# Regrouping the vector engine's per-expert gate-score products over the slots of an attention iteration

A Trainium2 kernel in raw Bass, reviewed for correctness before it was run.

## The reference

~~~python
import numpy as np
import jax
import jax.numpy as jnp
def _softmax(x, axis=-1):
    return jax.nn.softmax(x, axis=axis)
def _gelu(x):
    return jax.nn.gelu(x, approximate=True)
def _silu(x):
    return jax.nn.silu(x)
def _sigmoid(x):
    return jax.nn.sigmoid(x)
def _layernorm(x, axis=-1, eps=1e-05):
    m = jnp.mean(x, axis=axis, keepdims=True)
    v = jnp.var(x, axis=axis, keepdims=True)
    return (x - m) / jnp.sqrt(v + eps)
def _scatter_add(tgt, idx, src, axis=0):
    return tgt.at[idx].add(src)
def _segment_sum(src, seg, n):
    return jax.ops.segment_sum(src, seg, n)
kernel_name = 'mk_xattn_ffn_d1_seqx_r4_0defcc'
def setup_inputs(seed: int=0):
    np.random.seed(seed)
    _w = jnp.asarray
    def _rec_inputs():
        import jax
        import jax.numpy as jnp
        _rk = jax.random.key(seed)
        x = 7.22e-05 + 1 * jax.random.normal(jax.random.fold_in(_rk, 1), (64, 128, 256), jnp.float32)
        _lenS = 128 - jax.random.randint(jax.random.fold_in(_rk, 7), (64,), 0, max(1, 128 // 4) + 1, jnp.int32)
        _lenS2 = 128 - jax.random.randint(jax.random.fold_in(_rk, 8), (64,), 0, max(1, 128 // 4) + 1, jnp.int32)
        _ctx_768P = jax.random.normal(jax.random.fold_in(_rk, 11), (64, 16, 192), jnp.float32)
        _ctx_768c = jax.random.dirichlet(jax.random.fold_in(_rk, 511), 0.3 * jnp.ones((16,), jnp.float32), (64, 128))
        _ctx_768t = jnp.einsum('bsk,bkd->bsd', _ctx_768c, _ctx_768P)
        _ctx_768t = _ctx_768t * jax.lax.rsqrt(jnp.mean(jnp.square(_ctx_768t)) + 1e-12) * 0.953939
        ctx_768 = -0.000191848 + 0.999787 * (_ctx_768t + 0.3 * jax.random.normal(jax.random.fold_in(_rk, 611), (64, 128, 192), jnp.float32))
        return (x, ctx_768)
    x, ctx_768 = _rec_inputs()
    def _L0_xattn_setup():
        import jax, jax.numpy as jnp
        import numpy as np
        HEADS = 16
        DIM_HEAD = 64
        QUERY_DIM = 256
        CONTEXT_DIM = 192
        INNER = HEADS * DIM_HEAD
        SCALE = DIM_HEAD ** (-0.5)
        key = jax.random.key(seed)
        ks = jax.random.split(key, 7)
        B, Sq, Skv = (4, 512, 512)
        x = jax.random.normal(ks[0], (B, Sq, QUERY_DIM), dtype=jnp.float32)
        context = jax.random.normal(ks[1], (B, Skv, CONTEXT_DIM), dtype=jnp.float32)
        w_q = jax.random.normal(ks[2], (QUERY_DIM, INNER), dtype=jnp.float32) / np.sqrt(QUERY_DIM)
        w_k = jax.random.normal(ks[3], (CONTEXT_DIM, INNER), dtype=jnp.float32) / np.sqrt(CONTEXT_DIM)
        w_v = jax.random.normal(ks[4], (CONTEXT_DIM, INNER), dtype=jnp.float32) / np.sqrt(CONTEXT_DIM)
        w_o = jax.random.normal(ks[5], (INNER, QUERY_DIM), dtype=jnp.float32) / np.sqrt(INNER)
        b_o = jax.random.normal(ks[6], (QUERY_DIM,), dtype=jnp.float32) * 0.02
        return {'x': x, 'context': context, 'w_q': w_q, 'w_k': w_k, 'w_v': w_v, 'w_o': w_o, 'b_o': b_o}
    _L0_xattn_all = _L0_xattn_setup()
    _L0_xattn_in = {k: v for k, v in _L0_xattn_all.items() if k in ('w_q', 'w_k', 'w_v', 'w_o', 'b_o')}
    del _L0_xattn_all
    def _L0_ffn_setup():
        import jax, jax.numpy as jnp
        import numpy as np
        B, T, D, H, E = (4, 512, 256, 512, 8)
        TOP_K = int(E * 0.25)
        key = jax.random.key(seed)
        ks = jax.random.split(key, 6)
        x = jax.random.normal(ks[0], (B, T, D), dtype=jnp.float32)
        gate = jax.random.normal(ks[1], (D, E), dtype=jnp.float32)
        W1 = jax.random.normal(ks[2], (E, D, H), dtype=jnp.float32) * D ** (-0.5)
        b1 = jnp.zeros((E, H), dtype=jnp.float32)
        W2 = jax.random.normal(ks[3], (E, H, D), dtype=jnp.float32) * H ** (-0.5)
        b2 = jnp.zeros((E, D), dtype=jnp.float32)
        return {'x': x, 'gate': gate, 'W1': W1, 'b1': b1, 'W2': W2, 'b2': b2}
    _L0_ffn_all = _L0_ffn_setup()
    _L0_ffn_in = {k: v for k, v in _L0_ffn_all.items() if k in ('gate', 'W1', 'b1', 'W2', 'b2')}
    del _L0_ffn_all
    return {'x': x, 'ctx_768': ctx_768, 'L0_xattn_w_q': _L0_xattn_in['w_q'], 'L0_xattn_w_k': _L0_xattn_in['w_k'], 'L0_xattn_w_v': _L0_xattn_in['w_v'], 'L0_xattn_w_o': _L0_xattn_in['w_o'], 'L0_xattn_b_o': _L0_xattn_in['b_o'], 'L0_ffn_gate': _L0_ffn_in['gate'], 'L0_ffn_W1': _L0_ffn_in['W1'], 'L0_ffn_b1': _L0_ffn_in['b1'], 'L0_ffn_W2': _L0_ffn_in['W2'], 'L0_ffn_b2': _L0_ffn_in['b2']}
def reference(x, ctx_768, L0_xattn_w_q, L0_xattn_w_k, L0_xattn_w_v, L0_xattn_w_o, L0_xattn_b_o, L0_ffn_gate, L0_ffn_W1, L0_ffn_b1, L0_ffn_W2, L0_ffn_b2):
    import jax
    import jax.numpy as jnp
    def _L0_xattn_ref(x, context, w_q, w_k, w_v, w_o, b_o):
        import jax, jax.numpy as jnp
        import numpy as np
        HEADS = 16
        DIM_HEAD = 64
        QUERY_DIM = 256
        CONTEXT_DIM = 192
        INNER = HEADS * DIM_HEAD
        SCALE = DIM_HEAD ** (-0.5)
        B, Sq, _ = x.shape
        Skv = context.shape[1]
        q = (x @ w_q).reshape(B, Sq, HEADS, DIM_HEAD).transpose(0, 2, 1, 3)
        k = (context @ w_k).reshape(B, Skv, HEADS, DIM_HEAD).transpose(0, 2, 1, 3)
        v = (context @ w_v).reshape(B, Skv, HEADS, DIM_HEAD).transpose(0, 2, 1, 3)
        sim = jnp.einsum('bhid,bhjd->bhij', q, k) * SCALE
        attn = jax.nn.softmax(sim, axis=-1)
        out = jnp.einsum('bhij,bhjd->bhid', attn, v)
        out = out.transpose(0, 2, 1, 3).reshape(B, Sq, INNER)
        return out @ w_o + b_o
    def _L0_ffn_ref(x, gate, W1, b1, W2, b2):
        import jax, jax.numpy as jnp
        import numpy as np
        B, T, D, H, E = (4, 512, 256, 512, 8)
        TOP_K = int(E * 0.25)
        raw_gate = jax.nn.softmax(jnp.einsum('btd,de->bte', x, gate), axis=-1)
        topk_scores, topk_idx = jax.lax.top_k(raw_gate, TOP_K)
        mask = jax.nn.one_hot(topk_idx, E, dtype=raw_gate.dtype).sum(axis=-2)
        gate_topk = mask * raw_gate
        gate_topk = gate_topk / jnp.maximum(gate_topk.sum(axis=-1, keepdims=True), 1e-12)
        h = jax.nn.relu(jnp.einsum('btd,edh->beth', x, W1) + b1[None, :, None, :])
        expert_out = jnp.einsum('beth,ehd->betd', h, W2) + b2[None, :, None, :]
        out = jnp.einsum('bte,betd->btd', gate_topk, expert_out)
        return out
    x = x + _L0_xattn_ref(_layernorm(x, axis=-1), ctx_768, L0_xattn_w_q, L0_xattn_w_k, L0_xattn_w_v, L0_xattn_w_o, L0_xattn_b_o)
    x = x + _L0_ffn_ref(_layernorm(x, axis=-1), L0_ffn_gate, L0_ffn_W1, L0_ffn_b1, L0_ffn_W2, L0_ffn_b2)
    return x
_drawn_inputs = setup_inputs
def setup_inputs(seed=0):
    import zlib
    import numpy as np
    out = dict(_drawn_inputs(seed))
    spreads = {'L0_ffn_b1': (0.0, 0.1), 'L0_ffn_b2': (0.0, 0.1)}
    factors = {}
    for name, (base, spread) in spreads.items():
        noise = np.random.default_rng([zlib.crc32(name.encode()), seed]).standard_normal(out[name].shape)
        drawn = base * np.exp(spread * noise) if base else spread * noise
        out[name] = jnp.asarray(drawn.astype(out[name].dtype))
    for name, factor in factors.items():
        out[name] = (out[name] * factor).astype(out[name].dtype)
    return out
~~~

## The kernel before

This version passed the check below.

Parts that the change does not touch are left out, as marked.

~~~python
from contextlib import ExitStack
import numpy as np
import concourse.bass as bass
from concourse import mybir
F32, F32R, I32, BF16 = mybir.dt.float32, mybir.dt.float32r, mybir.dt.int32, mybir.dt.bfloat16
ALU = mybir.AluOpType
ACT = mybir.ActivationFunctionType
AX = mybir.AxisListType
P = 128
HEAD = 64
EPS_LN = 1e-5
GUARD = 1e-12
TOP = 2
BIG = float(1 << 17)
PREV, CUR, NEXT = "prev", "cur", "next"
BOTH, FROM0 = "both", "from0"
class Signal:
    def __init__(self, sem, events, pairs):
        self.sem, self.events, self.pairs = sem, events, pairs
    def present(self, it):
        last = {PREV: self.pairs, CUR: self.pairs - 1, NEXT: self.pairs - 2, BOTH: self.pairs, FROM0: self.pairs}
        first = {PREV: 1, CUR: 0, NEXT: -1, BOTH: -1, FROM0: 0}
# ... lines 23 to 39 left out
def program(nc, x, x_t, ctx, w_all, w_ot, b_o, b_oc, gate, gate_t, w12, b1, b2, out):
    tokens, D = x.shape
    C = ctx.shape[0]
    INNER = w_all.shape[2]
    HEADS = INNER // HEAD
    E = gate.shape[1]
    PAIRS = tokens // (2 * P)
    HALF = HEADS // 2
    CHUNKS = INNER // P
    SCALE = HEAD ** -0.5
    DC = D // P
    HC = b1.shape[1] // E
    H = HC * P
    TILE = 2 * P
    REGION = tokens + TILE
    TILES = (TOP * tokens + E * (TILE - 1)) // TILE
    EARLY = ((PAIRS - 2) * TOP * TILE - E * (TILE - 1)) // TILE
    LATE_TILES = TILES - EARLY
    SPARES = E - 1
    WIDE = D + E
    ROW = D + 1 + E
    assert C == P + HEAD and D == 2 * P and HEADS == 16 and PAIRS >= 4
    lists = nc.dram_tensor("lists", ((E + 1) * REGION, ROW), F32, kind="Internal").ap()
    QUARTERS, QUARTER = 4, 512
    HOME = QUARTERS * 2 * QUARTER
    halves = nc.dram_tensor("halves", (E * QUARTERS, P, 2, QUARTER), F32, kind="Internal").ap()
    assert DC * H == HC * D == 2 * QUARTER and E * QUARTERS == PAIRS
    ln_rows = nc.dram_tensor("ln_rows", (P, 2, 2), F32, kind="Internal").ap()
    A_SLOTS = [
# ... lines 69 to 77 left out
    A_SLOTS_LAST = A_SLOTS[:4] + [[], [("v10", CUR)], [("v11", CUR)], [("f0", BOTH)]]
    OUT_SLOTS = [
# ... lines 80 to 88 left out
    OUT_SLOTS_LAST = OUT_SLOTS[:4] + [[], [], [("v10", CUR)], [("v11", CUR), ("f0", BOTH)]]
    A_EVENTS = [e for slot in A_SLOTS for e in slot]
    A_BANKS = 4
    BANK_OF = {"q10": 0, "k10": 1, "o0": 2, "k11": 3, "q11": 0, "o1": 1, "v10": 2, "v11": 3,
               "q00": 0, "k00": 1, "q01": 2, "k01": 3, "v00": 1, "f0": 0, "v01": 2}
    HI_EVENTS = [e for e in A_EVENTS if e[0][0] in "qk"]
    DONE_EVENTS = [e for e in A_EVENTS if e[0][0] not in "qk"]
    UNITS = [(f"u{n}", CUR) for n in range(8)]
    LATE = [("u6", PREV), ("u7", PREV)] + [(f"u{n}", CUR) for n in range(6)]
    NEAR = [("u7", PREV)] + [(f"u{n}", CUR) for n in range(7)]
    VALUES = {1: ("w3", PREV), 3: ("w0", CUR), 5: ("w1", CUR), 7: ("w2", CUR)}
    LAST = {0: ("w2", PREV), 2: ("w3", PREV), 4: ("w0", CUR), 6: ("w1", CUR)}
    ex = ExitStack()
    with ex:
        def sem(name):
            return ex.enter_context(nc.semaphore(name))
        def signal(name, events):
            return Signal(sem(name), events, PAIRS)
        psum = [ex.enter_context(nc.psum_tensor(f"bank_{n}", [P, 512], F32))
                for n in ("a0", "a1", "a2", "a3", "s0", "s1", "t", "v")]
        bank_a, bank_s, bank_t, bank_v = psum[0:4], psum[4:6], psum[6], psum[7]
        def sb_in(stack):
            return lambda name, shape, dt=F32: stack.enter_context(nc.sbuf_tensor(name, shape, dt))
# ... lines 112 to 116 left out
        RAWS = 5
        UNIT = 1024
        STEPS = 4
        SPARE = STEPS * 2 * ROW - 2 * UNIT
        TOKENS = 4 * WIDE
# ... lines 122 to 127 left out
        with ExitStack() as a:
# ... lines 129 to 143 left out
            WORK, HOMES = 10 * UNIT, E * HOME
# ... lines 145 to 240 left out
            WEIGHTS = [(wq[0][:, c, :], wq[1][:, c, :]) for c in range(DC)]
# ... lines 242 to 245 left out
            NW = len(WEIGHTS)
            Q_READY, K_READY, V_READY = DC, DC + 2, DC + 4
            WHEN = {(-1, 3): (0, Q_READY), (-1, 5): (Q_READY, V_READY), (0, 4): (V_READY, NW)}
# ... lines 249 to 278 left out
            STATIC = 4 * STEPS
            LOOPED = TILES // STEPS * STEPS
            FIRST = EARLY // STEPS * STEPS - STEPS
# ... lines 282 to 306 left out
            RESULTS = UNIT + STEPS * 2 * ROW
# ... lines 308 to 324 left out
            T_EARLY, T_ENDS, T_ALL = 23, 24, 48
            bank_at = {name: a_bank(name) for name in ("o0", "o1", "f0")}
            PLACES_AT = 5
# ... lines 328 to 667 left out
                            act.wait_ge(q_in, (it + 1) * 16)
                            if not isinstance(it, int) or it > 0:
                                act.wait_ge(q_out, it * 16)
                            act.activation(q_both[:, 0:QUARTER].bitcast(F32R), q_raw, ACT.Copy).then_inc(q_hi, 1)
                        if isinstance(it, int) and (it, n) == (-1, 2):
                            act.wait_ge(gate_made, 2)
                            act.activation(gate_hl[:, :, 0, :], gate_c[:, :, :], ACT.Copy).then_inc(gate_high, 1)
                        if isinstance(it, int) and (it, n) == (0, 5):
                            wait(act, a_done, it, "o1")
                            act.activation(wo[0][:, :, D:], wo_gate[:, :, :], ACT.Copy).then_inc(gate_high, 1)
                        if n in VALUES and has(it, VALUES[n][1]):
                            hi_out(it, VALUES[n][0])
                act.dma_start(gate_sb[:, :, :], gate.rearrange("(c p) e -> p c e", p=P)).then_inc(gate_in, 16)
                act.dma_start(bo_col[:, :], b_oc).then_inc(gate_in, 16)
                iterations(act, body)
                def load_tile(j, u):
                    row = act.value_load(row_of[0:1, bass.ds(j, 1)], min_val=0,
                                         max_val=E * REGION + (SPARES - 1) * TILE)
                    act.dma_start(xs[:, u, :, :], lists[bass.ds(row, TILE), :].rearrange("(b p) d -> p b d", p=P)
                                  ).then_inc(x_tile[u], 16)
                def x_part(j, u):
                    act.wait_ge(x_full, j + 1)
                    act.activation(xst[0][:, u % 2, :, :], bank_x(j, u)[:, :].rearrange("p (c t) -> p c t", c=DC),
                                   ACT.Copy).then_inc(x_hi, 1)
                def set_weights(j, u):
                    e = act.value_load(weights_of[0:1, bass.ds(j, 1)], min_val=0, max_val=(E - 1) * HOME)
                    loads = act.value_load(loads_of[0:1, bass.ds(j, 1)], min_val=1, max_val=E)
                    act.wait_ge(at_home, loads)
                    act.activation(wst[u % 2][:, :, :, :], homes[:, bass.ds(e, 2 * DC * H)].rearrange(
                        "p (c s h) -> p c s h", c=DC, s=2), ACT.Copy)
                    act.activation(bst[:, u % 2, :], b1t[:, bass.ds(e // (HOME // HC), HC)], ACT.Copy).then_inc(w_set, 1)
                def weigh(j, u):
                    if isinstance(j, int) and j == 0:
                        act.wait_ge(q_out, 16 * PAIRS)
                    act.wait_ge(tagged, j + 1)
                    act.wait_ge(y_full, j + 1)
                    landed_from(act, j, u)
                    for b in range(2):
                        last = act.activation(ysum[:, u, b, :], bank_y[u % 2][:, b * D:(b + 1) * D], ACT.Copy,
                                              scale=tag[:, u, b:b + 1])
                    last.then_inc(y_scaled, 1)
                def h_part(j, u, half):
                    act.wait_ge(h_relu, 2 * j + 1 + half)
                    at = slice(half * HC // 2, (half + 1) * HC // 2)
                    act.activation(hidt[0][:, u % 2, at, :], hid[:, u % 2, at, :],
                                   ACT.Copy).then_inc(h_hi, 1)
                copy_t(PAIRS, "u6", 6)
                wait(act, a_full, PAIRS - 1, "v11")
                copy_t(PAIRS, "u7", 7)
                x_part(0, 0)
                act.wait_ge(table, T_EARLY)
                act.wait_ge(bias_in[0], 16)
                hi_out(PAIRS, "w3")
                set_weights(0, 0)
                x_part(1, 1)
                act.wait_ge(tagged, 1)
                load_tile(STEPS, 0)
                set_weights(1, 1)
                def tile_body(j0, count):
                    for u in range(count):
                        j = j0 + u
                        if (not isinstance(j, int) or j > 1) and present(j + STEPS - 1):
                            act.wait_ge(tagged, j)
                            load_tile(j + STEPS - 1, (u + STEPS - 1) % STEPS)
                        h_part(j, u, 0)
                        h_part(j, u, 1)
                        if not isinstance(j, int) or j > 0:
                            weigh(j - 1, (u - 1) % STEPS)
                        if present(j + 2):
                            x_part(j + 2, (u + 2) % STEPS)
                            set_weights(j + 2, (u + 2) % STEPS)
                        if isinstance(j, int) and j == 1:
                            numerators(PAIRS, g_last)
                def all_landed():
                    act.wait_ge(sent, 64 * PAIRS + 16)
                    act.wait_ge(padded, 16 * E)
                    act.wait_ge(spares_no, 16)
                tiles(act, tile_body, all_landed)
                weigh(TILES - 1, (TILES - 1) % STEPS)
            @block.vector
            def _(dve):
                def prepare(first, last):
                    for n in range(first, last):
                        dve.wait_ge(w_hi, n + 1)
                        hi, lo = WEIGHTS[n]
                        raw = raw_of(n, hi)
                        if lo is None:
                            raw, hi = raw[HEAD:P], hi[HEAD:P]
                            lo = hi
                        dve.tensor_tensor(lo, raw, hi.bitcast(F32), ALU.subtract).then_inc(w_lo, 1)
                done, routes = dve_step.sem, route_step.sem
                steps = (ln1_step.sem, dve_step.sem)
                def after_step(it, name):
                    wait(dve, dve_step, it, name)
                def lowest(it, n):
                    wait(dve, s_full, it, f"u{n}")
                    dve.tensor_reduce(low[:, n % 4, :], bank_s[n % 2][:, :].rearrange("p (h k) -> p h k", h=4),
                                      AX.X, ALU.min).then_inc(s_low.sem, 1)
                def inverse(it, name, n):
                    wait(dve, s_exp, it - 1 if n == 7 else it, name)
                    dve.reciprocal(inv[:, n % 4, :], total[:, n % 4, :]).then_inc(s_inv.sem, 1)
                def second_part(it, name):
                    src = a_bank(name)
                    kind, k = name[0], int(name[-1])
                    wait(dve, a_full, it, name)
                    if kind == "v":
                        last = dve.tensor_copy(vv[:, int(name[1]), k, :], src[:, :])
                    elif kind == "o" and isinstance(it, int) and it == 0:
                        last = dve.tensor_copy(wo_gate[:, :, :],
                                               src[:, 0:CHUNKS * E].rearrange("p (c e) -> p c e", c=CHUNKS))
                    elif kind == "o":
                        wait(dve, pool_step, it - 1, "xres")
                        if k == 0:
                            dve.wait_ge(x1_out, it * 16)
                        last = dve.tensor_tensor(x1[:, k, :], src[:, 0:WIDE], xres[:, k, :], ALU.add)
                    else:
                        if has(it, PREV):
                            base = run[:, :].rearrange("p (o e) -> p o e", o=1).to_broadcast([P, 2, E])
                            dve.tensor_tensor(p_pos[:, :, :], src[:, 0:2 * E].rearrange("p (b e) -> p b e", b=2),
                                              base, ALU.add).then_inc(routes, 1)
                            wait(dve, route_step, it, "p_pos")
                            last = dve.tensor_tensor(run[:, :], src[:, 2 * E:3 * E], run[:, :], ALU.add)
                        if has(it, NEXT) and by_products(it):
                            dve.tensor_reduce(x_two[:, :, :], src[:, 4 * E:8 * E].rearrange("p (b s e) -> p b e s", b=2, s=2),
                                              AX.X, ALU.add).then_inc(x_twice, 1)
                            dve.wait_ge(x_twice, it + 2)
                            wait(dve, pool_step, it, "x_gate")
                            for b in range(2):
                                last = dve.tensor_scalar(x_gate[:, b, :], x_two[:, b, :], shifted[:, 0, b:b + 1],
                                                         mean_var[:, 0, b, 1:2], ALU.mult, ALU.mult)
                    last.then_inc(a_done.sem, 1)
                def low_out(it, name):
                    if isinstance(it, int) and it == 0 and name == "w0":
                        dve.wait_ge(w_lo, NW)
                    wait(dve, v_hi, it - 1 if name == "w2" else it, name)
                    g, b = int(name[1]) // 2, int(name[1]) % 2
                    dve.tensor_tensor(ot[1][:, b, 4 * g:4 * g + 4, :], bank_v[:, :].rearrange("p (c q) -> p c q", c=4),
                                      ot[0][:, b, 4 * g:4 * g + 4, :].bitcast(F32), ALU.subtract).then_inc(v_lo.sem, 1)
                def statistics(k, src):
                    for b in range(2):
                        dve.bn_stats(stats[:, k, b, :], src[:, b, 0:D]).then_inc(steps[k], 1)
                def aggregate(it, k):
                    for b in range(2):
                        last = dve.bn_aggr(mean_var[:, k, b, :], stats[:, k, b, :])
                    last.then_inc(steps[k], 1)
                def normalise(it, src, dst):
                    wait(dve, pool_step, it, "rstd2")
                    for b in range(2):
                        last = dve.tensor_scalar(dst[b], src[:, b, 0:D], mean_var[:, 1, b, 0:1], rstd[:, 1, b:b + 1],
                                                 ALU.subtract, ALU.mult)
                    last.then_inc(done, 1)
                def of_tokens(it, k):
                    if isinstance(it, int) and it == -1:
                        rows_wide = bank_s[1][:, 2 * k * P:(2 * k + 2) * P].rearrange("p (b t) -> p b t", b=2)
                    else:
                        rows_wide = ln_all[:, :, :, k].rearrange("p t b -> p b t")
                    return rows_wide.rearrange("p (o b) t -> p o b t", o=1).to_broadcast([P, DC, 2, P])
                def normalise_turned(it):
                    dve.wait_ge(xt_in, (it + 2) * 16)
                    if isinstance(it, int) and it == -1:
                        dve.wait_ge(ln_first, 1)
                    else:
                        dve.wait_ge(ln_in, it * 16 + 16)
                    dve.tensor_tensor(xraw[:, :, :, :], xraw[:, :, :, :], of_tokens(it, 0), ALU.subtract).then_inc(xn_step.sem, 1)
                    wait(dve, xn_step, it, "centred")
                    dve.tensor_tensor(xraw[:, :, :, :], xraw[:, :, :, :], of_tokens(it, 1), ALU.mult).then_inc(xn_step.sem, 1)
                def low_of_tokens(it):
                    wait(dve, xa_hi, it, "x")
                    dve.tensor_tensor(xt[1][:, 0:DC, :], xraw.rearrange("p c b t -> p c (b t)"),
                                      xt[0][:, 0:DC, :].bitcast(F32), ALU.subtract).then_inc(xa_lo.sem, 1)
                def gate_max(it):
                    wait(dve, a_done, it, "o1")
                    dve.tensor_reduce(g_neg[:, :], x1[:, :, D:], AX.X, ALU.max, negate=True).then_inc(done, 1)
                def gate_from(it):
                    after_step(it, "g_neg")
                    wait(dve, pool_step, it, "rstd2")
                    dve.tensor_tensor(g_from[:, :], g_neg[:, :], rstd[:, 1, :], ALU.mult).then_inc(done, 1)
                def rows_of(it):
                    gate_from(it)
                    dve.wait_ge(sent, (it - 1) * 64 + 16)
                    normalise(it, x1, [rows[:, b, 0:D] for b in range(2)])
                def x_scores(it, first, many):
                    if first == 0 and isinstance(it, int) and it == 1:
                        dve.wait_ge(gate_b_made, 1)
                    elif first == 0:
                        dve.wait_ge(x_taken, it - 1)
                    if first == 11:
                        dve.wait_ge(x_begun, it)
                    for k in range(first, first + many):
                        b, e = k // E, k % E
                        last = dve.scalar_tensor_tensor(junk[:, k % 11, :], xin[:, b, :], 1.0, gate_b[:, e, :],
                                                        ALU.mult, ALU.mult, accum_out=x_two[:, b, e:e + 1])
                    if first == 0:
                        last.then_inc(x_begun, 1)
                    if first + many == 2 * E:
                        last.then_inc(x_twice, 1)
                def gate_parts():
                    dve.wait_ge(gate_mean, 1)
                    dve.tensor_tensor(gate_c[:, :, :], gate_sb[:, :, :], bank_v[:, 0:E].rearrange("p (o e) -> p o e", o=1)
                                      .to_broadcast([P, DC, E]), ALU.add).then_inc(gate_made, 1)
                X_SCORES = {1: (0, 5), 2: (5, 6), 3: (11, 3), 5: (14, 2)}
                def gate_low():
                    dve.wait_ge(gate_high, 1)
                    dve.tensor_tensor(gate_hl[:, :, 1, :], gate_c[:, :, :], gate_hl[:, :, 0, :].bitcast(F32),
                                      ALU.subtract).then_inc(gate_made, 1)
                def gate_top(it):
                    wait(dve, g_exps, it, "g_exp")
                    dve.tensor_copy(g_turn[:, :], g_exp[:, :, 0])
                    for b in range(2):
                        last = dve.max(g_best[:, b, :], g_exp[:, b, :])
                    last.then_inc(routes, 1)
                    wait(dve, route_step, it, "g_best")
                    dve.scalar_tensor_tensor(g_sum[:, :], g_best[:, :, 0], GUARD, g_best[:, :, 1],
                                             ALU.max, ALU.add).then_inc(routes, 1)
                    for b in range(2):
                        last = dve.max_index(g_where[:, b, :], g_best[:, b, :], g_exp[:, b, :])
                    last.then_inc(routes, 1)
                    wait(dve, route_step, it, "g_sum")
                    dve.reciprocal(g_inv[:, :], g_sum[:, :]).then_inc(routes, 1)
                    wait(dve, route_step, it, "g_where")
                    for b in range(2):
                        each = expert_no[:, :].rearrange("p (o e) -> p o e", o=1).to_broadcast([P, TOP, E])
                        last = dve.tensor_tensor(g_one[:, b, :, :], each, wide(g_where[:, b, 0:TOP], E), ALU.is_equal)
                    last.then_inc(routes, 1)
                    wait(dve, route_step, it, "g_one")
                    dve.tensor_tensor(g_mask[:, :, :], g_one[:, :, 0, :], g_one[:, :, 1, :], ALU.add).then_inc(routes, 1)
                def gate_weights(it):
                    wait(dve, route_step, it, "g_mask")
                    dve.tensor_tensor(g_sel[:, :, :], g_mask[:, :, :], g_exp[:, :, :], ALU.mult).then_inc(routes, 1)
                    wait(dve, route_step, it, "g_sel")
                    dve.tensor_tensor(rows[:, :, D + 1:ROW], g_sel[:, :, :], wide(g_inv[:, :], E),
                                      ALU.mult).then_inc(routes, 1)
                def slots_of(it):
                    for b in range(2):
                        place = p_pos[:, b, :].rearrange("p (o e) -> p o e", o=1).to_broadcast([P, TOP, E])
                        last = dve.tensor_tensor(p_one[:, b, :, :], g_one[:, b, :, :], place, ALU.mult)
                    last.then_inc(routes, 1)
                    wait(dve, route_step, it, "p_one")
                    dve.tensor_reduce(p_slot[:, :, :], p_one[:, :, :, :], AX.X, ALU.add).then_inc(routes, 1)
                    wait(dve, route_step, it, "p_slot")
                    dve.tensor_copy(slot[:, :, :], p_slot[:, :, :]).then_inc(routes, 1)
                def outcome(it, made_in, name, of):
                    if has(made_in, of):
                        second_part(made_in, name)
                    if name == "f0" and has(made_in, PREV):
                        slots_of(made_in)
                    if name == "f0" and has(it, CUR):
                        inverse(it + 1, "u7", 7)
                def body(it):
                    for n in range(8):
                        if isinstance(it, int) and (it, n) in WHEN:
                            prepare(*WHEN[it, n])
                        if has(it, CUR):
                            lowest(it, n)
                        if n == 1 and has(it, NEXT):
                            wait(dve, ln1_step, it, "bn1_1")
                            if not isinstance(it, int) or it > 0:
                                dve.wait_ge(ln_out, it * 16)
                            elif it == 0:
                                dve.wait_ge(ln_first, 1)
                        name, of = NEAR[n]
                        if n not in (0, 4) and has(it, of):
                            inverse(it, name, n - 1)
                        if n == 3 and has(it, NEXT) and not (isinstance(it, int) and it < 0):
                            normalise_turned(it)
                        if n == 1 and has(it, NEXT):
                            aggregate(it, 0)
                        if n == 4 and has(it, PREV):
                            aggregate(it, 1)
                        if n == 5 and has(it, PREV):
                            rows_of(it)
                        if n == 5 and has(it, NEXT) and not by_products(it):
                            x_scores(it, *X_SCORES[n])
                        if n == 4 and has(it, NEXT):
                            low_of_tokens(it)
                        made_in = it - 1 if n == 0 else it
                        if n == 7 and has(it, PREV):
                            gate_weights(it)
                        slots = OUT_SLOTS_LAST if isinstance(it, int) and it == PAIRS - 1 else OUT_SLOTS
                        for name, of in slots[n][:1]:
                            outcome(it, made_in, name, of)
                        if n == 6 and has(it, PREV):
                            gate_top(it)
                        if n in LAST and has(it, LAST[n][1]):
                            low_out(it, LAST[n][0])
                        for name, of in slots[n][1:]:
                            outcome(it, made_in, name, of)
                        if n == 4 and has(it, NEXT):
                            wait(dve, c_hi, it, "c")
                            dve.tensor_tensor(xt[1][:, DC:, :], cin[:, :, :], xt[0][:, DC:, :].bitcast(F32),
                                              ALU.subtract).then_inc(c_lo.sem, 1)
                        if n == 0 and has(it, NEXT):
                            dve.wait_ge(x_in, (it + 2) * 16)
                            statistics(0, xin)
                        if isinstance(it, int) and (it, n) == (-1, 1):
                            gate_parts()
                        if isinstance(it, int) and (it, n) == (-1, 2):
                            gate_low()
                            normalise_turned(it)
                        if isinstance(it, int) and (it, n) == (-1, 6):
                            dve.wait_ge(gate_mean, 2)
                            dve.tensor_copy(gate_rows[:, :], bank_v[:, 0:2 * E]).then_inc(gate_made, 1)
                        if isinstance(it, int) and (it, n) == (0, 6):
                            dve.wait_ge(gate_b_in, 16)
                            dve.wait_ge(gate_made, 4)
                            dve.tensor_tensor(gate_b, gate_b, wide(gate_less, D), ALU.add).then_inc(gate_b_made, 1)
                        if isinstance(it, int) and (it, n) == (0, 6):
                            dve.wait_ge(gate_high, 2)
                            dve.tensor_tensor(wo[1][:, :, D:], wo_gate[:, :, :], wo[0][:, :, D:].bitcast(F32),
                                              ALU.subtract).then_inc(gate_made, 1)
                        if isinstance(it, int) and it == PAIRS - 1 and n in (0, 1, 2, 4, 5):
                            (early_counts, early_places, early_experts, None, early_loads, early_rows)[n]()
                        if n == 3 and has(it, PREV):
                            wait(dve, a_done, it, "o1")
                            statistics(1, x1)
                            gate_max(it)
                            after_step(it, "bn2_1")
                        if n == 3 and has(it, NEAR[4][1]):
                            inverse(it, NEAR[4][0], 3)
                        if n in X_SCORES and n < 5 and has(it, NEXT) and not by_products(it):
                            x_scores(it, *X_SCORES[n])
                steps_of_table = [0]
                def step(instruction):
                    steps_of_table[0] += 1
                    instruction.then_inc(table, 1)
                    dve.wait_ge(table, steps_of_table[0])
                def sums_of(of):
                    step(dve.tensor_tensor(ahead_m[:, :, :], before[0:1, :, :],
                                           of[:, :].rearrange("p (o f) -> p o f", o=1).to_broadcast([1, E, E]),
                                           ALU.mult))
                    step(dve.tensor_reduce(ahead[:, :], ahead_m[:, :, :], AX.X, ALU.add))
                def begins_of(of):
                    step(dve.tensor_tensor(upto[:, :], ahead[:, :], of[:, :], ALU.add))
                    step(dve.scalar_tensor_tensor(begin[:, 0:E], ahead[:, :], -float(TILE), region0[0:1, :],
                                                  ALU.mult, ALU.add))
                def experts_from(first, n, space):
                    past, expert_f, _, _, _, _ = passing(space, n)
                    step(dve.tensor_tensor(jump[:, :], begin[:, 1:E + 1], begin[:, 0:E], ALU.subtract))
                    step(dve.tensor_tensor(past, tile_no[:, 0:n].rearrange("p (j o) -> p j o", o=1)
                                           .to_broadcast([1, n, E]),
                                           upto[:, :].rearrange("p (o e) -> p o e", o=1).to_broadcast([1, n, E]),
                                           ALU.is_ge))
                    step(dve.tensor_reduce(expert_f, past, AX.X, ALU.add))
                    step(dve.tensor_scalar(expert_of[:, first:first + n], expert_f, float(E - 1), None, ALU.min))
                def loads_from(first, n, space):
                    _, expert_f, _, _, _, _ = passing(space, n)
                    step(dve.tensor_scalar(weights_of[:, first:first + n], expert_f, float(E - 1), float(HOME),
                                           ALU.min, ALU.mult))
                    step(dve.tensor_scalar(loads_of[:, first:first + n], expert_f, float(E - 1), 1.0,
                                           ALU.min, ALU.add))
                def offsets_of(n, space):
                    past, _, offset_f, _, _, _ = passing(space, n)
                    step(dve.tensor_tensor(past, past,
                                           jump[:, :].rearrange("p (o e) -> p o e", o=1).to_broadcast([1, n, E]),
                                           ALU.mult))
                    step(dve.tensor_reduce(offset_f, past, AX.X, ALU.add))
                def rows_from(first, n, space):
                    _, _, offset_f, row_f, _, _ = passing(space, n)
                    step(dve.scalar_tensor_tensor(row_f, tile_no[:, 0:n], float(TILE), offset_f,
                                                  ALU.mult, ALU.add))
                    step(dve.tensor_scalar(row_of[:, first:first + n], row_f, begin[:, 0:1], None, ALU.add))
                def needs_from(first, n, space):
                    _, _, _, _, opens, laps = passing(space, n)
                    own, ahead_of_it = slice(max(first, 1), first + n), slice(max(first, 1) - 1, first + n - 1)
                    many = own.stop - own.start
                    step(dve.tensor_tensor(opens[:, 0:many], expert_of[:, own], expert_of[:, ahead_of_it], ALU.not_equal))
                    step(dve.tensor_tensor(laps[:, 0:many], opens[:, 0:many], half_no[:, own], ALU.add))
                    step(dve.tensor_scalar(need_of[:, own], laps[:, 0:many], 1.0, 32.0, ALU.max, ALU.mult))
                def early_counts():
                    wait(dve, a_done, PAIRS - 2, "f0")
                    dve.wait_ge(numbered, 3)
                    step(dve.tensor_tensor(count[:, :], run[0:1, :], region0[0:1, :], ALU.subtract))
                    step(dve.tensor_copy(up_i[:, :], count[:, :]))
                    step(dve.tensor_scalar(tiles_i[:, :], up_i[:, :], TILE.bit_length() - 1, None,
                                           ALU.arith_shift_right))
                    step(dve.tensor_copy(full_f[:, :], tiles_i[:, :]))
                def early_places():
                    sums_of(full_f)
                    begins_of(full_f)
                def early_experts():
                    experts_from(0, EARLY, early_space)
                def early_loads():
                    loads_from(0, EARLY, early_space)
                    step(dve.tensor_scalar(early[:, :], ahead[:, :], -1.0, float(EARLY), ALU.mult, ALU.add))
                    step(dve.scalar_tensor_tensor(early[:, :], early[:, :], 0.0, full_f[:, :], ALU.max, ALU.min))
                def early_rows():
                    offsets_of(EARLY, early_space)
                    rows_from(0, EARLY, early_space)
                    needs_from(0, EARLY, early_space)
                    assert steps_of_table[0] == T_EARLY
                def late_counts():
                    wait(dve, a_done, PAIRS, "f0")
                    step(dve.tensor_copy(end_of[:, :], run[0:1, :]))
                    assert steps_of_table[0] == T_ENDS
                    step(dve.tensor_tensor(count[:, :], run[0:1, :], region0[0:1, :], ALU.subtract))
                    step(dve.tensor_scalar(up_i[:, :], count[:, :], float(TILE - 1), None, ALU.add))
                    step(dve.tensor_scalar(tiles_i[:, :], up_i[:, :], TILE.bit_length() - 1, None,
                                           ALU.arith_shift_right))
                def late_left():
                    step(dve.tensor_copy(tiles_f[:, :], tiles_i[:, :]))
                    step(dve.tensor_tensor(left[:, :], tiles_f[:, :], early[:, :], ALU.subtract))
# ... lines 1069 to 1398 left out
def kernel(x, ctx_768, L0_xattn_w_q, L0_xattn_w_k, L0_xattn_w_v, L0_xattn_w_o, L0_xattn_b_o, L0_ffn_gate,
# ... lines 1400 to 1403 left out
    B, S, D = x.shape
    E, _, H = L0_ffn_W1.shape
# ... lines 1406 to 1425 left out
    aps = [nc.dram_tensor(k, a.shape, mybir.dt.from_np(a.dtype), kind="ExternalInput").ap() for k, a in arrays.items()]
    out = nc.dram_tensor("out", (B * S + E * 2 * P, D), F32, kind="ExternalOutput").ap()
# ... lines 1428 to 1431 left out
~~~

## The change

For most token pairs, the vector engine computes the sixteen gate scores of the next pair (two token blocks by eight experts) with `scalar_tensor_tensor` and `accum_out`, spread over slots of the attention loop. The change deals these products out differently. Slot 1 takes the whole of token block 0, slot 2 takes six products of block 1, slot 3 takes none, and slot 5 still takes the last two. This frees slot 3, which already carries statistics, the gate maximum and `normalise_turned`, and leaves the arithmetic as it was.

~~~diff
--- before.py
+++ after.py
@@ -864,9 +864,9 @@
                 def gate_parts():
                     dve.wait_ge(gate_mean, 1)
                     dve.tensor_tensor(gate_c[:, :, :], gate_sb[:, :, :], bank_v[:, 0:E].rearrange("p (o e) -> p o e", o=1)
                                       .to_broadcast([P, DC, E]), ALU.add).then_inc(gate_made, 1)
-                X_SCORES = {1: (0, 5), 2: (5, 6), 3: (11, 3), 5: (14, 2)}
+                X_SCORES = {1: (0, 8), 2: (8, 6), 5: (14, 2)}
                 def gate_low():
                     dve.wait_ge(gate_high, 1)
                     dve.tensor_tensor(gate_hl[:, :, 1, :], gate_c[:, :, :], gate_hl[:, :, 0, :].bitcast(F32),
                                       ALU.subtract).then_inc(gate_made, 1)
~~~

## The check

The check is the build for the chip, then a run in the instruction-level simulator with its race detector on. The run must end, and the outputs must be finite and agree with the reference within bounds. The ways it can end:

A. it passes
B. a data race: two accesses to the same memory (SBUF, PSUM or DRAM) that nothing orders, a PSUM bank conflict among them
C. a semaphore race: a wait that different increments can meet, or an increment or clear that is not ordered with a wait and can change what the wait sees
D. deadlock or hang: instructions wait on each other for ever, whether the build finds the cycle, the simulator stops, or the run times out
E. NaN or inf turns up in an output or on the way
F. wrong values: finite, but they differ from the reference by more than the check allows
G. a read of memory that was never written or still holds another tile's data, or an access out of bounds
H. the build refuses the kernel: no space, an operand or instruction that the hardware rules do not allow, or a check of the builder such as low-precision accumulation
I. the chip stops the program with an error

## The review, before the run

**Coverage and signals.** The groups (0, 8), (8, 6), (14, 2) cover k = 0..15 once each, with E = 8. `x_twice` still rises once per iteration, because 14 + 2 == 2 * E. `x_begun` still rises once, now on k = 7 instead of k = 4. No wait needs a value that is no longer produced, so nothing points to a hang.

**`x_two`.** Each k writes its own column `x_two[:, b, e:e + 1]`. Reuse across iterations is guarded by `dve.wait_ge(x_taken, it - 1)` (or, at it == 1, by the wait for `bn1_1` at n == 1) in front of k = 0, so it also covers products moved earlier. Consumers wait for `x_twice`, raised by k = 15. Safe.

**`xin`, `gate_b`.** `x_in` is waited on at n == 0 before `statistics(0, xin)`. `gate_b` is waited on before the first use. Products only move earlier, after those waits, and the last use stays at n == 5. Safe.

**`junk`.** This is the place that deserves the least trust. The output goes to `junk[:, k % 11, :]`, so eleven slots serve sixteen products:
- k = 0..10 write slots 0..10.
- k = 11..15 write slots 0..4 again.

In the old grouping, k = 0..4 formed the first group and its last instruction raised `x_begun`. The group starting at 11 then ran `if first == 11: dve.wait_ge(x_begun, it)`, so every reused slot was known to be written before it was rewritten.

In the new table no group has `first == 11`. The starts are 0, 8 and 14, so the wait is never emitted. The group (8, 6) contains k = 11, 12, 13, which write slots 0, 1, 2. Those were written by k = 0, 1, 2 at the end of slot n == 1 of the same iteration.

**Could another wait order them?** The old code already relies on a later increment covering earlier vector instructions: k = 15 alone signals for k = 5..14. So any wait whose cause lies after k = 2 in the vector stream would do. The vector waits between the two groups, all in slot 2, include:
- `lowest(it, 2)` waits for `s_full` of u2. Bank `s0` is released by the work up to u1, whose minimum was taken at n == 1 before the products.
- `inverse(it, "u1", 1)` waits for `s_exp` of u1, which follows the minimum of u1. That was issued at n == 1 before the products.
- `low_out` of w3 PREV waits for `v_hi`, which follows u6 and u7 of the previous pair.
- An output event, if slot 2 has one, waits for `a_full`. Block 0 (`o0`) needs w0 and w2 PREV, the latter lowered at n == 0. Block 1 (`o1`) would need `low_out` of w3 from slot 2 itself, and the listing leaves `OUT_SLOTS` out. `o1` being due by n == 3 fits slot 3 better.

None of the visible chains comes back from a vector instruction issued after the first products. The first one that does is `inverse(it, "u2", 2)` at n == 3, which is where the old rewrite stood. The last two products at n == 5 rewrite slots 3 and 4 and are probably covered by that chain.

**Does same-engine order suffice?** The Bass notes say same-engine waits are often required. The Trainium skill's VectorE page says the pipeline drain does not make a same-engine dependence safe without a semaphore, though its measurement is of read-after-write. The kernel itself spends eleven scratch slots and a dedicated semaphore on values nobody is seen to read. It also waits for `p_pos` before overwriting `run`, a write-after-read on one engine. Both suggest that the checker reports unsynchronised overlap within the vector queue.

**Values.** `junk` appears to be scratch and the accumulators are separate, so results should not move. No shape, dtype or allocation changes. The definition of `junk` is not shown, so aliasing with another buffer is a smaller open risk and would also show as a race.

**Chances.** A 13%, B 81%, C 1%, D 1%, E 0.5%, F 1.5%, G 1%, H 0.5%, I 0.5%.

Forecast: B

## The result

The version failed with a data race.

~~~text
RaceCondition: Single-core race (core 0)
WRITE(stage_room) without proper synchronization with prior op WRITE(stage_room) which is DVE instruction #70, but this WRITE is only synchronized with DVE instructions through #66.
Prior Instruction I-3599 : DVE TensorScalarPtr wait:S[gate_b_made]>=1 out=[dt.float32@stage_room_set+1056:[[6248, 128], [1, 256]], dt.float32@x_two_set:[[16, 128], [1, 1]]] in=[dt.float32@xin_set:[[512, 128], [1, 256]], 1, dt.float32@wo_t_set:[[2048, 128], [1, 256]]] op0=AluOpType.mult reverse0=False op1=AluOpType.mult reverse1=False apply_transpose=False is_tensor_scalar_addr=False is_scalar_tensor_tensor=True is_tensor_tensor_scan=False negate_second_output=False 
Current Instruction I-3620 : DVE TensorScalarPtr out=[dt.float32@stage_room_set+1056:[[6248, 128], [1, 256]], dt.float32@x_two_set+11:[[16, 128], [1, 1]]] in=[dt.float32@xin_set+256:[[512, 128], [1, 256]], 1, dt.float32@wo_t_set+768:[[2048, 128], [1, 256]]] op0=AluOpType.mult reverse0=False op1=AluOpType.mult reverse1=False apply_transpose=False is_tensor_scalar_addr=False is_scalar_tensor_tensor=True is_tensor_tensor_scan=False negate_second_output=False 
  Fi
~~~

## The repair

A later version passed the same check. Against the failing version:

~~~diff
--- before.py
+++ after.py
@@ -859,19 +859,19 @@
                                                         ALU.mult, ALU.mult, accum_out=x_two[:, b, e:e + 1])
                     if first == 0:
                         last.then_inc(x_begun, 1)
                     if first + many == 2 * E:
                         last.then_inc(x_twice, 1)
                 def gate_parts():
                     dve.wait_ge(gate_mean, 1)
                     dve.tensor_tensor(gate_c[:, :, :], gate_sb[:, :, :], bank_v[:, 0:E].rearrange("p (o e) -> p o e", o=1)
                                       .to_broadcast([P, DC, E]), ALU.add).then_inc(gate_made, 1)
-                X_SCORES = {1: (0, 8), 2: (8, 6), 5: (14, 2)}
+                X_SCORES = {1: [(0, 8)], 2: [(8, 3), (11, 3)], 5: [(14, 2)]}
                 def gate_low():
                     dve.wait_ge(gate_high, 1)
                     dve.tensor_tensor(gate_hl[:, :, 1, :], gate_c[:, :, :], gate_hl[:, :, 0, :].bitcast(F32),
                                       ALU.subtract).then_inc(gate_made, 1)
                 def gate_top(it):
                     wait(dve, g_exps, it, "g_exp")
                     dve.tensor_copy(g_turn[:, :], g_exp[:, :, 0])
                     for b in range(2):
                         last = dve.max(g_best[:, b, :], g_exp[:, b, :])
@@ -931,19 +931,20 @@
                         if n == 3 and has(it, NEXT) and not (isinstance(it, int) and it < 0):
                             normalise_turned(it)
                         if n == 1 and has(it, NEXT):
                             aggregate(it, 0)
                         if n == 4 and has(it, PREV):
                             aggregate(it, 1)
                         if n == 5 and has(it, PREV):
                             rows_of(it)
                         if n == 5 and has(it, NEXT) and not by_products(it):
-                            x_scores(it, *X_SCORES[n])
+                            for first, many in X_SCORES[n]:
+                                x_scores(it, first, many)
                         if n == 4 and has(it, NEXT):
                             low_of_tokens(it)
                         made_in = it - 1 if n == 0 else it
                         if n == 7 and has(it, PREV):
                             gate_weights(it)
                         slots = OUT_SLOTS_LAST if isinstance(it, int) and it == PAIRS - 1 else OUT_SLOTS
                         for name, of in slots[n][:1]:
                             outcome(it, made_in, name, of)
                         if n == 6 and has(it, PREV):
@@ -979,19 +980,20 @@
                             (early_counts, early_places, early_experts, None, early_loads, early_rows)[n]()
                         if n == 3 and has(it, PREV):
                             wait(dve, a_done, it, "o1")
                             statistics(1, x1)
                             gate_max(it)
                             after_step(it, "bn2_1")
                         if n == 3 and has(it, NEAR[4][1]):
                             inverse(it, NEAR[4][0], 3)
                         if n in X_SCORES and n < 5 and has(it, NEXT) and not by_products(it):
-                            x_scores(it, *X_SCORES[n])
+                            for first, many in X_SCORES[n]:
+                                x_scores(it, first, many)
                 steps_of_table = [0]
                 def step(instruction):
                     steps_of_table[0] += 1
                     instruction.then_inc(table, 1)
                     dve.wait_ge(table, steps_of_table[0])
                 def sums_of(of):
                     step(dve.tensor_tensor(ahead_m[:, :, :], before[0:1, :, :],
                                            of[:, :].rearrange("p (o f) -> p o f", o=1).to_broadcast([1, E, E]),
                                            ALU.mult))
~~~

## Why

The fault is that the new table `X_SCORES = {1: (0, 8), 2: (8, 6), 5: (14, 2)}` no longer meets a condition inside `x_scores`. Sixteen products write eleven scratch slots through `junk[:, k % 11, :]`. The products k = 11..15 therefore rewrite slots 0..4, first written by k = 0..4 of the same iteration. The rewrite was ordered by two lines: `if first == 11:` and `dve.wait_ge(x_begun, it)`. The condition is tied to a group starting exactly at 11. The old table had such a group, `3: (11, 3)`; the new starts are 0, 8 and 14. The wait is never emitted, although the last product of the first group still raises `x_begun`.

The tool's message can be read off instruction by instruction:

- The prior write waits on `S[gate_b_made]>=1`. `x_scores` emits that wait only for `first == 0` with `it == 1`. Its accumulator goes to `x_two_set` at offset 0, so it is k = 0 of that iteration and it writes slot 0.
- The current write puts its accumulator at `x_two_set+11`, reads `xin_set+256` (b = 1) and `wo_t_set+768` (e = 3, since 3 × 256 = 768). With k = 8b + e this is k = 11, and 11 % 11 = 0.
- Both outputs are `stage_room_set+1056:[[6248, 128], [1, 256]]`, which is the same slot to the byte. Any later iteration would put its own k = 0 between the two, so this k = 11 belongs to `it == 1` as well.

The checker says the current write is synchronized only through DVE instruction #66, while k = 0 is #70. The waits the vector engine passed between them lead back only to work issued before the product group. Program order on one engine does not count as ordering here.

The line of the repair that cures the fault is `2: [(8, 3), (11, 3)]`. The second group starts at 11, so `dve.wait_ge(x_begun, it)` is emitted again, now in slot 2. `x_begun` rises once per iteration, on k = 7, and the first of these iterations is `it == 1`, so the value `it` demands this iteration's increment. When k = 7 is complete, k = 0..7 are covered. That includes slots 0, 1 and 2 for k = 11..13, and slots 3 and 4 for k = 14 and 15. The products k = 8..10 touch slots 8..10, which no earlier product of this iteration wrote. This is a real order, not a silenced check.

The loop `for first, many in X_SCORES[n]:` at the `n < 5` call site is needed so that slot 2 can issue two groups. The same loop at the `n == 5` call site only unpacks the new list form around one group and adds no order. Turning the entries for slots 1 and 5 into lists has nothing to do with the race.

Some points stay open. The report shown is one pair; k = 12 and 13 follow k = 11 with no wait between, so their rewrites of slots 1 and 2 are just as unordered, but the report does not show whether k = 14 and 15 were covered by the waits in slots 3 to 5. What the numbers #66 and #70 count beyond vector instructions is not stated. Emitting the wait inside the product loop at k == 11, with the table of the failing version, should give the same order; this was not run.

## On a chip

Harm to the outputs is not shown and looks unlikely: both writes go to scratch that no visible line reads under the name `junk`, and the sums land in separate columns of `x_two`. This rests on the code as printed, where the definition of `junk` is left out. The Trainium skill's page "VectorE: DVE Perf Modes" measures stale reads after a write on the same engine without a semaphore, but gives no measurement of two writes in a row.

## The review in hindsight

The forecast was right, and the reported pair is one of the three that the review named. The deciding step was to set the group starts against the condition: "The starts are 0, 8 and 14, so the wait is never emitted." From there the review counted k = 11..13 onto slots 0..2 and asked whether any other wait covered them.

Tracing the slot 2 waits that it listed back to their causes gave "None of the visible chains comes back from a vector instruction issued after the first products." The message agrees: ordered through #66, with k = 0 at #70. The review also looked past the argument that `junk` is never read and judged the checker by the kernel's own habit of waiting on same-engine dependences.

The risk of `junk` aliasing another buffer was kept open. The message does place `junk` inside `stage_room`, but the reported pair is slot 0 against itself, so that risk played no part. The remark that k = 14 and 15 are "probably covered" by a chain in slot 3 is not decided by any run.

## What to carry to other kernels

When work is regrouped by changing a table, search the consuming function for conditions on the group's start or end, since a wait or an increment may hang on one exact value. Count every rotating scratch slot again (here sixteen products over eleven slots) and name the wait that stands between each write and its rewrite. The race detector objected here to two writes by one engine to the same bytes with no wait ordering them, although nothing visible reads them, so scratch needs an order too.
